# A change to a kernel

A Trainium2 kernel in raw Bass. Each change is traced through the code before it is run; then its result is given, and at the end why.

## The inputs

From the reference program:

~~~python
kernel_name = 'mk_xattn_ffn_d1_seqx_r8_d2ed59'
~~~

The reference program's inputs, by name, type and shape:

~~~text
x: float32 [8, 128, 256]
ctx_2048: float32 [8, 128, 256]
L0_xattn_Wq: float32 [256, 256]
L0_xattn_Wk: float32 [64, 256]
L0_xattn_Wv: float32 [64, 256]
L0_xattn_Wfc: float32 [256, 256]
L0_xattn_bfc: float32 [256]
L0_ffn_Wr: float32 [64, 256]
L0_ffn_router_bias: float32 [64]
L0_ffn_affinity: float32 [64, 4]
L0_ffn_te_W1: float32 [128, 256]
L0_ffn_te_b1: float32 [128]
L0_ffn_te_W2: float32 [4, 128]
L0_ffn_te_b2: float32 [4]
L0_ffn_Wg: float32 [64, 256, 64]
L0_ffn_Wu: float32 [64, 256, 64]
L0_ffn_Wd: float32 [64, 64, 256]
L0_ffn_Sg: float32 [2, 256, 256]
L0_ffn_Su: float32 [2, 256, 256]
L0_ffn_Sd: float32 [2, 256, 256]
~~~

## The kernel

This version passes the check below. Parts that the changes do not touch are left out, as marked.

~~~python
from contextlib import ExitStack
import concourse.bass as bass
# ... lines 3 to 8 stand in the diff
P = 128
B, T, D = 8, 128, 256
NC = D // P
HEADS, GROUPS = 32, 8
J = HEADS // GROUPS
HD = D // HEADS
STRIP = 32
SG = P // STRIP
NG = GROUPS // SG
E, F = 64, 64
TOPK = 4
H_SHARED = 256
N_SHARED = 2
ND = 4
TOK = B * T
HALF = TOK // 2
SHARED_UNITS = N_SHARED * H_SHARED // P
EXPERT_UNITS = E * F // P
UNITS = SHARED_UNITS + EXPERT_UNITS
EPS = 1e-5
# ... lines 29 to 34 stand in the diff
    with ExitStack() as stack:
        def sb(name, shape, dt=F32):
            return stack.enter_context(nc.sbuf_tensor(name, shape, dt))
        def sem(name):
            return stack.enter_context(nc.semaphore(name))
        bank = [stack.enter_context(nc.psum_tensor(f"bank{i}", [P, 512], F32)) for i in range(8)]
        S_ps, ST_ps, O_ps, MA, MB = bank[0:2], bank[2:4], bank[4:6], bank[6], bank[7]
        G_ps, U_ps = bank[0], bank[1]
        ACC = [bank[2:4], bank[4:6]]
        ident = sb("ident", [P, P])
        onesel_raw = sb("onesel_raw", [2 * HEADS, GROUPS * P])
        onesel = sb("onesel", [2 * HEADS, GROUPS * P], F32R)
        jmask = sb("jmask", [2 * HEADS, J])
        inv_t = sb("inv_t", [P, 2])
# ... lines 49 to 51 left out
        wr_n = sb("wr_n", [E, D])
        w1_n = sb("w1_n", [P, D])
        w2_n = sb("w2_n", [ND, P])
        aff_n = sb("aff_n", [E, ND])
        wqT = sb("wqT", [P, NC * D])
# ... lines 57 to 64 stand in the diff
        bfc_b = sb("bfc_b", [P, D])
        b1_c = sb("b1_c", [P, 1])
        b2_b = sb("b2_b", [B, ND])
        rbias_b = sb("rbias_b", [P, E])
# ... lines 69 to 80 stand in the diff
        krep = sb("krep", [P, GROUPS * STRIP], F32R)
        qT = [sb(f"qT{i}", [P, NG * J * T], F32R) for i in range(2)]
        kT = [sb(f"kT{i}", [P, NG * SG * T], F32R) for i in range(2)]
# ... lines 84 to 86 left out
        ml = sb("ml", [P, 2, HEADS, 2], F32R)
        Dm = sb("Dm", [2 * HEADS, J * T], F32R)
        Pr = [sb(f"Pr{g}", [P, J * T]) for g in range(GROUPS)]
        O_sb = [sb(f"O_sb{i}", [P, J * T]) for i in range(NG)]
# ... lines 91 to 97 stand in the diff
        h1T = sb("h1T", [P, B])
        td = sb("td", [B, ND])
        tdm = sb("tdm", [B, 1])
        tds = sb("tds", [B, 1])
        tdr = sb("tdr", [B, 1])
# ... lines 103 to 108 stand in the diff
        rep = sb("rep", [P, B, E + 8])
        sel = sb("sel", [P, B, E])
        lmax = sb("lmax", [P, B])
        ex = sb("ex", [P, B, E])
        z_all = sb("z_all", [P, B])
        z_top = sb("z_top", [P, B])
        cw = sb("cw", [P, B, E])
        cT = sb("cT", [E, TOK])
        raw = [sb(f"raw{i}", [P, 3 * D]) for i in range(2)]
        whi = [sb(f"whi{i}", [P, 3 * D], F32R) for i in range(2)]
        wlo = [sb(f"wlo{i}", [P, 3 * D], F32R) for i in range(2)]
        cb = [sb(f"cb{i}", [P, TOK]) for i in range(2)]
        sil = [sb(f"sil{i}", [P, HALF]) for i in range(2)]
        su = [sb(f"su{i}", [P, HALF]) for i in range(2)]
        hh = [sb(f"hh{i}", [P, HALF]) for i in range(2)]
        hhi = [sb(f"hhi{i}", [P, HALF], F32R) for i in range(2)]
        hlo = [sb(f"hlo{i}", [P, HALF], F32R) for i in range(2)]
        yT = sb("yT", [P, NC, TOK])
        y = sb("y", [P, B * D])
        NW = ["ident", "wq", "wkv", "onesel", "jmask", "wfc", "wr", "w1", "w2", "aff", "bfc", "b1", "b2", "rbias"]
        arrived = {n: sem(f"arrived_{n}") for n in NW}
        x_first, x_rest = sem("x_first"), sem("x_rest")
        ctx_arrived = [sem(f"ctx_arrived{i}") for i in range(2)]
        raw_in = [sem(f"raw_in{i}") for i in range(2)]
        cb_in = [sem(f"cb_in{i}") for i in range(2)]
        c_out = sem("c_out")
        y_out = sem("y_out")
# ... lines 136 to 153 stand in the diff
                return 0 <= k < B
            for n in range(FIRST_N, LOOP[0]):
                body(n, n % 2, has)
# ... lines 157 to 163 left out
        def wait(eng, s, value):
            if isinstance(value, int) and value <= 0:
                return
            eng.wait_ge(s, value)
        block = stack.enter_context(nc.Block())
        @block.sync
        def _(sp):
# ... lines 171 to 215 left out
            with sp.Fori(1, B // 2) as t:
                for i in range(2):
                    sp.wait_ge(pe_T1, 2 * t + i - 1)
                    sp.dma_start(ctx_in[i][:], ctx.rearrange("b p d -> (b p) d")[bass.ds((2 * t + i) * P, P), :])\
                      .then_inc(ctx_arrived[i], 16)
            for u in range(2, SHARED_UNITS):
                sp.wait_ge(g_wlo, u - 1)
                load_unit(u % 2, *shared(u))
# ... lines 224 to 230 stand in the diff
                load_combine(u % 2, u)
            with sp.Fori((SHARED_UNITS + 2) // 2, (UNITS) // 2) as t:
                u = 2 * t
                for i in range(2):
                    sp.wait_ge(g_wlo, u + i - 1)
# ... lines 236 to 290 left out
                u = 2 * t
                for i in range(2):
                    split(i, u + i, 24 * u + 48, True)
# ... lines 294 to 301 stand in the diff
                if has(n + 1):
                    k = n + 1
                    act.wait_ge(pe_QKT, 3 * k + 1)
                    wait(act, pe_ST, 8 * k - 8)
                    if isinstance(k, int) and k < 2:
                        act.wait_ge(g_zero, k + 1)
                    for s in range(SG):
                        last = nc.scalar.activation(
# ... lines 310 to 314 left out
                for g in range(GROUPS):
                    if has(n):
                        act.wait_ge(pe_ST, 8 * n + g + 1)
                        wait(act, pe_PV, 2 * n - 1 + g // SG)
                        nc.scalar.activation(Pr[g][:], ST_ps[g % 2][:], exp, scale=SCALE).then_inc(a_exp, 1)
                    if g == 0 and has(n - 1):
                        evac_O(n - 1, 1)
                    if g == 3 and has(n + 2):
                        k = n + 2
# ... lines 324 to 329 stand in the diff
                        nc.scalar.activation(attnT[:], MB[:, 0:D], copy).then_inc(a_attnT, 1)
                    if g == 5 and has(n + 2):
                        k = n + 2
                        act.wait_ge(pe_PJ, k + 1)
                        wait(act, pe_QKT, 3 * k)
# ... lines 335 to 341 left out
                        nc.scalar.activation(qv[:, :, 0:4:2, :],
                                             MA[:, 0:D].rearrange("p (h a d) -> p h a d", h=HEADS, a=1)
                                             .broadcast_to([P, HEADS, 2, HD]), copy).then_inc(a_qkv, 1)
                    if g == 6 and has(n):
                        evac_O(n, 0)
            def evac_O(k, G):
                act.wait_ge(pe_PV, 2 * k + G + 1)
# ... lines 349 to 362 stand in the diff
                for m in range(2):
                    s = slice(m * D, (m + 1) * D)
                    if pairs:
                        ins = nc.scalar.activation(whi[i][:, s].rearrange("p (c e f) -> p c e f", c=NC, e=2),
                                                   raw[i][:, s].rearrange("p (e c f) -> p c e f", c=NC, e=2), copy)
                    else:
                        ins = nc.scalar.activation(whi[i][:, s], raw[i][:, s], copy)
                ins.then_inc(a_whi, 1)
                wait(act, pe_D, 2 * u - 2)
                nc.scalar.activation(whi[i][:, 2 * D:], raw[i][:, 2 * D:], copy).then_inc(a_whi, 1)
            def silu(v, half):
                act.wait_ge(pe_G, v + 1)
                wait(act, v_su, v - 1)
                nc.scalar.activation(sil[half][:], G_ps[:], ACT.Silu).then_inc(a_sil, 1)
            def hidden_hi(v, half):
# ... lines 378 to 387 stand in the diff
                    silu(v, half)
                    if half == 0:
                        if u + 1 < SHARED_UNITS:
                            weights_hi(1 - u % 2, u + 1, 48 * ((u + 1) // 2 + 1), False)
# ... lines 392 to 401 stand in the diff
                u = 2 * t
                for i in range(2):
# ... lines 404 to 409 left out
            for u in range(UNITS - 2, UNITS):
                for half in range(2):
                    silu(2 * u + half, half)
                    if half == 0 and u + 1 < UNITS:
                        weights_hi(1, u + 1, 24 * (UNITS - 2) + 48, True)
                    hidden_hi(2 * u + half, half)
            act.wait_ge(pe_D, 2 * UNITS)
            for half in range(2):
# ... lines 418 to 461 stand in the diff
                                        AX_X, ALU.max).then_inc(v_max, 1)
            def normalise(k, G):
                src = (MA, MB)[G][:].rearrange("p (j s r) -> p j s r", j=J, s=SG)
                dve.wait_ge(pe_OT, 2 * k + G + 1)
                r = rec[:, G, :].rearrange("p (j s a) -> p j s a", j=J, a=1)
                nc.vector.reciprocal(r, src[:, :, :, HD:HD + 1]).then_inc(v_rec, 1)
                dve.wait_ge(v_rec, 2 * k + G + 1)
                wait(dve, pe_AT, k)
                nc.vector.tensor_tensor(attn[:, G * P:(G + 1) * P].rearrange("p (s j d) -> p j s d", s=SG, j=J),
# ... lines 471 to 476 stand in the diff
                    nc.vector.tensor_copy(qT[1 - odd][:, J * T:], MB[:]).then_inc(v_qT, 1)
# ... lines 478 to 490 stand in the diff
                        kv = krep[:].rearrange("p (g r d) -> p g r d", g=GROUPS, r=4)
                        nc.vector.tensor_tensor(kv[:, :, 2:4, :],
                                                MA[:, D:D + 64].rearrange("p (g a d) -> p g a d", g=GROUPS, a=1)
                                                .broadcast_to([P, GROUPS, 2, HD]), kv[:, :, 0:2, :].bitcast(F32), ALU.subtract)
# ... lines 495 to 507 left out
                if has(n - 1):
# ... lines 509 to 512 left out
                    row = xb_all[:, bass.ds(k * D, D)]
                    nc.vector.tensor_tensor(row, MB[:, 0:D], row, ALU.add).then_inc(v_x2, 1)
                if has(k1):
                    dve.wait_ge(pe_MT, k1 + 1)
                    wait(dve, pe_ST, 8 * k1)
                    if isinstance(k1, int) and k1 == 0:
                        dve.wait_ge(arrived["jmask"], 16)
                    nc.vector.tensor_tensor(Dm[:].rearrange("p (j t) -> p j t", j=J),
# ... lines 521 to 608 stand in the diff
                if n_cb is None:
                    wait(dve, v_hlo, v - 1)
                    nc.vector.tensor_tensor(hh[half][:], U_ps[:], sil[half][:], ALU.mult).then_inc(v_su, 1)
                    dve.wait_ge(v_su, v + 1)
                    nc.vector.engine_nop().then_inc(v_h, 1)
                else:
# ... lines 615 to 617 left out
                    nc.vector.tensor_tensor(hh[half][:], su[half][:], cb[i][:, half * HALF:(half + 1) * HALF],
                                            ALU.mult).then_inc(v_h, 1)
                dve.wait_ge(a_hhi, v + 1)
                nc.vector.tensor_tensor(hlo[half][:], hh[half][:], hhi[half][:].bitcast(F32), ALU.subtract).then_inc(v_hlo, 1)
            for v in range(2 * SHARED_UNITS):
# ... lines 623 to 629 stand in the diff
                    for half in range(2):
                        hidden(2 * (u + i) + half, half, i, 16 * (u - SHARED_UNITS) + 32)
            dve.wait_ge(pe_D, 2 * UNITS)
            for half in range(2):
                nc.vector.tensor_copy(yT[:, 1, half * HALF:(half + 1) * HALF], ACC[half][1][:]).then_inc(v_yT, 1)
# ... lines 635 to 639 left out
        def _(pe):
            mm = nc.tensor.matmul
            def turn(out_, in_):
                k = in_.shape[0]
                return nc.tensor.transpose(out_, in_, ident[0:k, 0:k])
# ... lines 645 to 659 left out
            for c in range(NC):
                last = turn(bank[2][:, NC * P + c * E:NC * P + (c + 1) * E], wr_n[:, c:D:NC])
            last.then_inc(pe_w, 1)
            for n_ in ("w1", "w2", "aff"):
                pe.wait_ge(arrived[n_], 16)
            for c in range(NC):
                turn(bank[3][:, c * P:(c + 1) * P], w1_n[:, c:D:NC])
            turn(bank[3][:, NC * P:NC * P + ND], w2_n[:])
# ... lines 668 to 674 stand in the diff
                def scores_by_query(i):
                    k, G, o = n + 1, i // J, 1 - odd
                    if i == 0:
                        pe.wait_ge(a_kT, k + 1)
                        pe.wait_ge(a_qT, k + 1)
# ... lines 680 to 683 left out
                    if i > 1:
                        pe.wait_ge(v_max, 8 * k + i - 1)
                    mm(S_ps[i % 2][:], qT[o][:, i * T:(i + 1) * T], kT[o][:, G * SG * T:(G + 1) * SG * T],
                       start=True, stop=True).then_inc(pe_S, 1)
                def scores_by_key(g):
# ... lines 689 to 694 stand in the diff
                    mm(ST_ps[g % 2][:], onesel[:, g * P:(g + 1) * P], Dm[:], start=False, stop=True).then_inc(pe_ST, 1)
                def values(k, par, G):
                    pe.wait_ge(g_V, k + 1)
                    pe.wait_ge(a_exp, 8 * k + SG * G + SG)
                    wait(pe, a_O, 2 * k - 1 + G)
                    for s in range(SG):
                        g = SG * G + s
                        last = mm(O_ps[G][rows(s), :], Vw[par][:, g * STRIP:(g + 1) * STRIP], Pr[g][:], start=True, stop=True)
# ... lines 703 to 713 left out
                if has(n + 1):
# ... lines 715 to 717 left out
                    for G in range(NG):
                        last = turn(S_ps[0][:, G * T:(G + 1) * T], krep[:, G * P:(G + 1) * P].bitcast(F32))
# ... lines 720 to 723 left out
                for g in range(GROUPS):
                    if has(n):
                        scores_by_key(g)
                    if g == 0 and has(n + 1):
                        wait(pe, v_x2, n - 1)
                        query_operand(n + 1, 1)
                    if g == 1 and has(n - 1):
                        if has(n + 1):
                            pe.wait_ge(a_qT, n + 2)
                        heads_by_query(n - 1, 0)
                    if g == 2 and has(n - 1):
                        if has(n + 1):
                            pe.wait_ge(v_qT, n + 2)
                        else:
                            pe.wait_ge(v_x2, n - 1)
                        heads_by_query(n - 1, 1)
                    if g == 3 and has(n + 2):
# ... lines 741 to 744 left out
                        elif has(n + 1):
                            pe.wait_ge(v_qT, n + 2)
                        pe.wait_ge(v_xn, k + 1)
                        for c in range(NC):
                            turn(MB[:, c * T:(c + 1) * T], xn[:, c * P:(c + 1) * P])
# ... lines 750 to 755 stand in the diff
                            pe.wait_ge(a_xcT, n + 3)
                        for c in range(NC):
                            last = turn(MB[:, c * T:(c + 1) * T], attn[:, c * P:(c + 1) * P])
                        last.then_inc(pe_AT, 1)
# ... lines 760 to 766 stand in the diff
                        for c in range(NC):
                            mm(MA[:, 0:D], xcT[:, c * T:(c + 1) * T], wqT[:, c * D:(c + 1) * D], start=(c == 0), stop=(c == NC - 1))
                        for c in range(NC):
                            last = mm(MA[:, D:D + P], xcT[:, D + c * T:D + (c + 1) * T], wkvT[:, c * P:(c + 1) * P],
# ... lines 771 to 774 left out
                    if g == 7 and has(n - 1):
                        pe.wait_ge(a_attnT, n)
                        for c in range(NC):
                            last = mm(MB[:, 0:D], attnT[:, c * T:(c + 1) * T], wfcT[:, c * D:(c + 1) * D],
# ... lines 779 to 783 left out
                if has(n + 1):
                    k = n + 1
                    pe.wait_ge(v_ml, k + 1)
                    if isinstance(k, int) and k == 0:
# ... lines 788 to 806 stand in the diff
            def domains_logits():
# ... lines 808 to 827 stand in the diff
                    if b % (B // 2) == B // 2 - 1:
                        last.then_inc(pe_cT, 1)
            def product(out_, w_hi, w_lo, r_hi, r_lo, chunks, first, last_):
                n_ = 3 * len(chunks)
                i = 0
                for c in chunks:
                    for w, r in ((w_hi, r_hi), (w_hi, r_lo), (w_lo, r_hi)):
                        ins = mm(out_, w(c), r(c), start=(first and i == 0), stop=(last_ and i == n_ - 1))
                        i += 1
                return ins
            def gate_up(v, half, i):
                t = slice(half * HALF, (half + 1) * HALF)
                for m, (bank_, free, done) in enumerate(((G_ps, a_sil, pe_G), (U_ps, v_su, pe_U))):
                    wait(pe, free, v)
                    product(bank_[:], lambda c: whi[i][:, m * D + c * P:m * D + (c + 1) * P],
                            lambda c: wlo[i][:, m * D + c * P:m * D + (c + 1) * P],
                            lambda c: x2hi[:, c, t], lambda c: x2lo[:, c, t], range(NC), True, True).then_inc(done, 1)
            def down(v, half, i, first=False, last_=False):
                pe.wait_ge(v_hlo, v + 1)
                for dh in range(NC):
                    ins = product(ACC[half][dh][:], lambda c: whi[i][:, 2 * D + dh * P:2 * D + (dh + 1) * P],
# ... lines 849 to 862 stand in the diff
            def two_units(u, final=False):
                for i in range(2):
# ... lines 865 to 875 left out
            for q in range(4):
                if q >= 2:
                    pe.wait_ge(v_y, q - 1)
                for b in (2 * q, 2 * q + 1):
                    for dh in range(NC):
# ... lines 881 to 889 stand in the diff
def kernel(**inputs):
    import numpy as _np
# ... lines 892 to 896 left out
    rows = _np.arange(2 * HEADS)
# ... lines 898 to 906 left out
~~~

## The check

Each version is built for the chip and then run in the instruction-level simulator with its race detector on. The run must end, and the outputs must be finite and agree with the reference within bounds. A version can fail by a data race, a semaphore race, a deadlock, NaN or inf, wrong values, a read of memory that it has not written, or a refusal by the build. The simulator fills memory that was never written with NaN and refuses most reads of bytes that still belong to an earlier tile.

## Change 1, to the kernel above

~~~diff
--- before.py
+++ after.py
@@ -3,6 +3,7 @@
 from concourse import mybir
 F32 = mybir.dt.float32
 F32R = mybir.dt.float32r
+I32 = mybir.dt.int32
 ACT = mybir.ActivationFunctionType
 ALU = mybir.AluOpType
 AX_X = mybir.AxisListType.X
@@ -29,6 +30,15 @@
 SCALE = float(HD) ** -0.5
 GUARD = 1e-8
 FAR = 3.0e38
+GATE = ("logits without the domains' share", "domain logits", "their maximum", "domain logits less their maximum",
+        "one over the domains' sum", "half the domain shares", "shares by domain", "shares for every token",
+        "logits", "largest logit", "logits less their maximum", "logits with bias", "eight largest",
+        "four largest and fillers", "four largest struck out", "chosen", "sum of exp", "exp of the chosen",
+        "their sum", "guarded sum", "one over it", "combine weights", "combine weights by expert")
+LN_STEPS = 13
+ROOT_GUESS = float(0x5F375A86)
+def gate_step(name):
+    return GATE.index(name) + 1
 def build(nc, x, ctx, Wq, Wk, Wv, Wfc, bfc, Wr, rbias, aff, W1, b1, W2, b2, Wg, Wu, Wd, Sg, Su, Sd,
           ident_d, onesel_d, jmask_d, out):
     c_dram = nc.dram_tensor("combine_scratch", (E, TOK), F32, kind="Internal").ap()
@@ -57,8 +67,7 @@
         wfcT = sb("wfcT", [P, NC * D])
         wkvT = sb("wkvT", [P, NC * P])
         wrT = sb("wrT", [P, NC * E])
-        wrT_hi = sb("wrT_hi", [P, NC * E], F32R)
-        wrT_lo = sb("wrT_lo", [P, NC * E], F32R)
+        wrT_hl = sb("wrT_hl", [P, NC, 2, E], F32R)
         w1T = sb("w1T", [P, NC * P])
         w2T = sb("w2T", [P, ND])
         affT = sb("affT", [ND, E])
@@ -69,12 +78,11 @@
         x_all = sb("x_all", [P, B * D])
         ctx_in = [sb(f"ctx_in{i}", [P, D]) for i in range(2)]
         xb_all = sb("xb_all", [P, B * D])
-        stats = [sb(f"stats{i}", [P, B * 6]) for i in range(2)]
-        mv = [sb(f"mv{i}", [P, B * 2]) for i in range(2)]
-        var = [sb(f"var{i}", [P, B]) for i in range(2)]
-        std = [sb(f"std{i}", [P, B]) for i in range(2)]
-        rstd = [sb(f"rstd{i}", [P, B]) for i in range(2)]
-        newton = sb("newton", [P, B])
+        stats = sb("stats", [P, 2, 6])
+        mv = sb("mv", [P, 2, 2])
+        var = sb("var", [P, 2])
+        rstd = sb("rstd", [P, 2])
+        newton = sb("newton", [P, 2])
         xn = sb("xn", [P, D])
         xcT = sb("xcT", [P, 2 * D])
         qrep = sb("qrep", [P, HEADS * STRIP], F32R)
@@ -91,7 +99,7 @@
         rec = sb("rec", [P, NG, J * SG])
         attn = sb("attn", [P, D])
         attnT = sb("attnT", [P, D])
-        x2n = [sb(f"x2n{i}", [P, D]) for i in range(2)]
+        x2n = sb("x2n", [P, D])
         x2hi = sb("x2hi", [P, NC, TOK], F32R)
         x2lo = sb("x2lo", [P, NC, TOK], F32R)
         xmT = sb("xmT", [P, NC, B])
@@ -103,6 +111,7 @@
         tdn = sb("tdn", [B, ND])
         tdT = sb("tdT", [ND, B])
         tdb = sb("tdb", [ND, B * T])
+        lg_hi = sb("lg_hi", [P, B, E])
         lg = sb("lg", [P, B, E])
         lb = sb("lb", [P, B, E + 8])
         top = sb("top", [P, B, 8])
@@ -136,18 +145,17 @@
         pe_w = sem("pe_w")
         pe_T1, pe_PJ, pe_QKT, pe_S, pe_MT, pe_ST, pe_PV, pe_OT, pe_AT, pe_FC, pe_XT = (
             sem(f"pe_{n}") for n in ("T1", "PJ", "QKT", "S", "MT", "ST", "PV", "OT", "AT", "FC", "XT"))
-        pe_h1, pe_td, pe_tdT, pe_logits, pe_cT = (sem(f"pe_{n}") for n in ("h1", "td", "tdT", "logits", "cT"))
+        pe_lg, pe_h1, pe_td, pe_tdT, pe_dom, pe_cT = (sem(f"pe_{n}") for n in ("lg", "h1", "td", "tdT", "dom", "cT"))
         pe_G, pe_U, pe_D, pe_Y = (sem(f"pe_{n}") for n in ("G", "U", "D", "Y"))
-        a_w, a_std, a_xcT, a_qkv, a_kT, a_qT, a_exp, a_O, a_attnT, a_x2hi = (
-            sem(f"a_{n}") for n in ("w", "std", "xcT", "qkv", "kT", "qT", "exp", "O", "attnT", "x2hi"))
-        a_h1, a_td, a_ex, a_sil, a_hhi, a_whi, a_yT = (sem(f"a_{n}") for n in ("h1", "td", "ex", "sil", "hhi", "whi", "yT"))
-        (v_w, v_const, v_stat, v_ln, v_ln2, v_xn, v_lo, v_qT, v_max, v_mhi, v_ml, v_D, v_rec, v_norm, v_x2,
-         v_stat2, v_x2n, v_x2lo) = (
-            sem(f"v_{n}") for n in ("w", "const", "stat", "ln", "ln2", "xn", "lo", "qT", "max", "mhi", "ml",
-                                    "D", "rec", "norm", "x2", "stat2", "x2n", "x2lo"))
+        a_w, a_xcT, a_qkv, a_kT, a_qT, a_exp, a_O, a_attnT, a_x2hi = (
+            sem(f"a_{n}") for n in ("w", "xcT", "qkv", "kT", "qT", "exp", "O", "attnT", "x2hi"))
+        a_lg, a_h1, a_td, a_ex, a_sil, a_hhi, a_whi, a_yT = (sem(f"a_{n}") for n in ("lg", "h1", "td", "ex", "sil", "hhi", "whi", "yT"))
+        (v_w, v_const, v_ln, v_xn, v_lo, v_qT, v_max, v_mhi, v_ml, v_D, v_rec, v_norm, v_x2, v_x2n, v_x2lo) = (
+            sem(f"v_{n}") for n in ("w", "const", "ln", "xn", "lo", "qT", "max", "mhi", "ml", "D", "rec", "norm",
+                                    "x2", "x2n", "x2lo"))
         v_gate, v_su, v_h, v_hlo, v_yT, v_y = (sem(f"v_{n}") for n in ("gate", "su", "h", "hlo", "yT", "y"))
         g_const, g_zero, g_xb, g_V, g_wlo = (sem(f"g_{n}") for n in ("const", "zero", "xb", "V", "wlo"))
-        FIRST_N, LAST_N = -2, B
+        FIRST_N, LAST_N = -2, B + 1
         LOOP = (2, 6)
         def iterations(eng, body):
             def has(k):
@@ -224,7 +232,7 @@
             for u in range(SHARED_UNITS, SHARED_UNITS + 2):
                 wait(sp, g_wlo, u - 1)
                 load_unit(u % 2, *experts(u))
-            sp.wait_ge(v_gate, GATE_STEPS)
+            sp.wait_ge(v_gate, gate_step("combine weights by expert"))
             sp.dma_start(c_dram, cT[:]).then_inc(c_out, 16)
             sp.wait_ge(c_out, 16)
             for u in range(SHARED_UNITS, SHARED_UNITS + 2):
@@ -294,8 +302,6 @@
         @block.scalar
         def _(act):
             copy, exp = ACT.Copy, ACT.Exp
-            act.wait_ge(v_ln, 1)
-            nc.scalar.activation(std[0][:], var[0][:], ACT.Sqrt).then_inc(a_std, 1)
             act.wait_ge(pe_w, 2)
             nc.scalar.activation(wfcT[:], bank[1][:], copy).then_inc(a_w, 1)
             def body(n, odd, has):
@@ -324,6 +330,12 @@
                         act.wait_ge(pe_T1, k + 1)
                         wait(act, pe_PJ, k)
                         nc.scalar.activation(xcT[:], MB[:], copy).then_inc(a_xcT, 1)
+                    if g == 4 and has(n - 2):
+                        k = n - 2
+                        act.wait_ge(pe_XT, k + 1)
+                        nc.scalar.activation(xmT[:, :, bass.ds(k, 1)], MA[:, D:D + NC].rearrange("p (c a) -> p c a", a=1), copy)
+                        nc.scalar.activation(x2hi[:, :, bass.ds(k * T, T)], MA[:, 0:D].rearrange("p (c t) -> p c t", c=NC),
+                                             copy).then_inc(a_x2hi, 1)
                     if g == 4 and has(n - 1):
                         act.wait_ge(pe_AT, n)
                         wait(act, pe_FC, n - 1)
@@ -349,14 +361,6 @@
                 wait(act, pe_OT, 2 * k - 1 + G)
                 nc.scalar.activation(O_sb[G][:], O_ps[G][:], copy).then_inc(a_O, 1)
             iterations(act, body)
-            act.wait_ge(v_ln2, 1)
-            nc.scalar.activation(std[1][:], var[1][:], ACT.Sqrt).then_inc(a_std, 1)
-            for k in range(B):
-                m = bank[k % 4]
-                act.wait_ge(pe_XT, k + 1)
-                nc.scalar.activation(xmT[:, :, k:k + 1], m[:, D:D + NC].rearrange("p (c a) -> p c a", a=1), copy)
-                nc.scalar.activation(x2hi[:, :, k * T:(k + 1) * T], m[:, 0:D].rearrange("p (c t) -> p c t", c=NC),
-                                     copy).then_inc(a_x2hi, 1)
             def weights_hi(i, u, n_raw, pairs):
                 act.wait_ge(raw_in[i], n_raw)
                 wait(act, pe_U, 2 * u - 2)
@@ -378,10 +382,14 @@
                 act.wait_ge(v_h, v + 1)
                 wait(act, pe_D, v - 1)
                 nc.scalar.activation(hhi[half][:], hh[half][:], copy).then_inc(a_hhi, 1)
-            weights_hi(0, 0, 48, False)
+            for i in range(2):
+                act.wait_ge(pe_lg, i + 1)
+                nc.scalar.activation(lg_hi[:, i * B // 2:(i + 1) * B // 2, :],
+                                     ACC[1][i][:].rearrange("p (b m e) -> p b m e", b=B // 2, m=2)[:, :, 0, :], copy).then_inc(a_lg, 1)
             act.wait_ge(pe_h1, 1)
             act.wait_ge(arrived["b1"], 16)
             nc.scalar.activation(h1T[:], MA[:, 0:B], ACT.Gelu, bias=b1_c[:, 0:1]).then_inc(a_h1, 1)
+            weights_hi(0, 0, 48, False)
             for u in range(SHARED_UNITS):
                 for half in range(2):
                     v = 2 * u + half
@@ -392,10 +400,10 @@
                         else:
                             weights_hi(0, u + 1, 24 * (u + 1) + 48, True)
                     if v == 1:
-                        act.wait_ge(v_gate, 3)
+                        act.wait_ge(v_gate, gate_step("domain logits less their maximum"))
                         nc.scalar.activation(td[:], td[:], exp, accum_out=tds[:, 0:1]).then_inc(a_td, 1)
-                    if v == 4:
-                        act.wait_ge(v_gate, GATE_EX)
+                    if v == 3:
+                        act.wait_ge(v_gate, gate_step("logits less their maximum"))
                         nc.scalar.activation(ex[:], ex[:], exp).then_inc(a_ex, 1)
                     hidden_hi(v, half)
             with act.Fori((SHARED_UNITS) // 2, (UNITS - 2) // 2) as t:
@@ -418,44 +426,41 @@
                 nc.scalar.activation(yT[:, 0, half * HALF:(half + 1) * HALF], ACC[half][0][:], copy).then_inc(a_yT, 1)
         @block.vector
         def _(dve):
-            nc.vector.memset(td[:], 0.0)
+            nc.vector.memset(mv[:], 1.0).then_inc(v_const, 1)
             dve.wait_ge(pe_w, 1)
             for cG in range(NC * NG):
                 nc.vector.tensor_copy(wqT[:, cG * P:(cG + 1) * P].rearrange("p (j s d) -> p j s d", j=J, s=SG),
                                       bank[0][:, cG * P:(cG + 1) * P].rearrange("p (s j d) -> p j s d", j=J, s=SG))
             dve.wait_ge(pe_w, 3)
             nc.vector.tensor_copy(wkvT[:], bank[2][:, 0:NC * P]).then_inc(v_w, 1)
-            dve.wait_ge(arrived["onesel"], 16)
-            nc.vector.tensor_copy(onesel[:], onesel_raw[:]).then_inc(v_const, 1)
-            def aggregate(i, done):
-                for b in range(B):
-                    last = nc.vector.bn_aggr(mv[i][:, 2 * b:2 * b + 2], stats[i][:, 6 * b:6 * b + 6])
-                last.then_inc(done, 1)
-                dve.wait_ge(done, B + 1)
-            def inverse_deviation(i, done):
-                v = mv[i][:].rearrange("p (b m) -> p b m", m=2)[:, :, 1]
-                nc.vector.tensor_scalar(var[i][:], v, EPS, None, ALU.add).then_inc(done, 1)
-                dve.wait_ge(a_std, i + 1)
-                nc.vector.reciprocal(rstd[i][:], std[i][:]).then_inc(done, 1)
-                dve.wait_ge(done, 2)
-                nc.vector.tensor_tensor(newton[:], rstd[i][:], rstd[i][:], ALU.mult).then_inc(done, 1)
-                dve.wait_ge(done, 3)
-                nc.vector.tensor_tensor(newton[:], newton[:], var[i][:], ALU.mult).then_inc(done, 1)
-                dve.wait_ge(done, 4)
-                nc.vector.tensor_scalar(newton[:], newton[:], -0.5, 1.5, ALU.mult, ALU.add).then_inc(done, 1)
-                dve.wait_ge(done, 5)
-                nc.vector.tensor_tensor(rstd[i][:], rstd[i][:], newton[:], ALU.mult).then_inc(done, 1)
-                dve.wait_ge(done, 6)
-            def layernorm(i, src, k, dst, done):
-                nc.vector.tensor_scalar(dst, src, mv[i][:, bass.ds(2 * k, 1)], rstd[i][:, bass.ds(k, 1)],
-                                        ALU.subtract, ALU.mult).then_inc(done, 1)
-            dve.wait_ge(x_first, 16)
-            dve.wait_ge(x_rest, 16)
-            for b in range(B):
-                nc.vector.bn_stats(stats[0][:, 6 * b:6 * b + 6], x_all[:, b * D:(b + 1) * D]).then_inc(v_stat, 1)
-            dve.wait_ge(v_stat, B)
-            aggregate(0, v_stat)
-            inverse_deviation(0, v_ln)
+            dve.wait_ge(v_const, 1)
+            def deviations(n, has):
+                done = [LN_STEPS * (n - FIRST_N)]
+                def step(ins):
+                    done[0] = done[0] + 1
+                    ins.then_inc(v_ln, 1)
+                    dve.wait_ge(v_ln, done[0])
+                sides = [(i, k, rows) for i, k, rows in ((0, n + 2, x_all), (1, n - 2, xb_all)) if has(k)]
+                for i, k, rows in sides:
+                    if i == 1:
+                        dve.wait_ge(v_x2, k + 1)
+                    dve.wait_ge(x_first if isinstance(k, int) and k == 0 else x_rest, 16)
+                    last = nc.vector.bn_stats(stats[:, i, :], rows[:, bass.ds(k * D, D)])
+                step(last)
+                dve.wait_ge(v_const, 1)
+                for i, k, rows in sides:
+                    last = nc.vector.bn_aggr(mv[:, i, :], stats[:, i, :])
+                step(last)
+                step(nc.vector.tensor_scalar(var[:], mv[:, :, 1], EPS, None, ALU.add))
+                step(nc.vector.tensor_scalar(rstd[:].bitcast(I32), var[:].bitcast(I32), -0.5, ROOT_GUESS, ALU.mult, ALU.add))
+                for _ in range(3):
+                    step(nc.vector.scalar_tensor_tensor(out=newton[:], in0=rstd[:], scalar=-0.5, in1=rstd[:],
+                                                        op0=ALU.mult, op1=ALU.mult))
+                    step(nc.vector.tensor_tensor(newton[:], newton[:], var[:], ALU.mult))
+                    step(nc.vector.scalar_tensor_tensor(out=rstd[:], in0=newton[:], scalar=1.5, in1=rstd[:],
+                                                        op0=ALU.add, op1=ALU.mult))
+            def layernorm(i, src, dst, done):
+                nc.vector.tensor_scalar(dst, src, mv[:, i, 0:1], rstd[:, i:i + 1], ALU.subtract, ALU.mult).then_inc(done, 1)
             def maximum(k, par, g):
                 dve.wait_ge(pe_S, 8 * k + g + 1)
                 nc.vector.tensor_reduce(mx[par][:, J * g:J * g + J], S_ps[g % 2][:].rearrange("p (j t) -> p j t", j=J),
@@ -471,6 +476,7 @@
                                         src[:, :, :, 0:HD], r.broadcast_to([P, J, SG, HD]), ALU.mult).then_inc(v_norm, 1)
             def body(n, odd, has):
                 k1 = n + 1
+                deviations(n, has)
                 if has(k1):
                     dve.wait_ge(pe_QKT, 3 * k1 + 3)
                     wait(dve, pe_ST, 8 * k1 - 8)
@@ -478,13 +484,22 @@
                 if has(n + 2):
                     k = n + 2
                     wait(dve, pe_T1, k)
-                    layernorm(0, x_all[:, bass.ds(k * D, D)], k, xn[:], v_xn)
+                    layernorm(0, x_all[:, bass.ds(k * D, D)], xn[:], v_xn)
+                if has(n - 2):
+                    k = n - 2
+                    wait(dve, pe_XT, k)
+                    layernorm(1, xb_all[:, bass.ds(k * D, D)], x2n[:], v_x2n)
                 for g in range(GROUPS):
                     if has(k1):
                         for i in SCORES_AT[g]:
                             maximum(k1, 1 - odd, i)
                     if g in (1, 2) and has(n - 1):
                         normalise(n - 1, g - 1)
+                    if g == 4 and has(n - 2):
+                        k = n - 2
+                        dve.wait_ge(a_x2hi, k + 1)
+                        nc.vector.tensor_tensor(x2lo[:, :, bass.ds(k * T, T)], MA[:, 0:D].rearrange("p (c t) -> p c t", c=NC),
+                                                x2hi[:, :, bass.ds(k * T, T)].bitcast(F32), ALU.subtract).then_inc(v_x2lo, 1)
                     if g == 5 and has(n + 2):
                         k = n + 2
                         dve.wait_ge(a_qkv, k + 1)
@@ -521,88 +536,84 @@
                                             S_ps[1][0:2 * HEADS, 0:T].rearrange("p (a t) -> p a t", a=1).broadcast_to([2 * HEADS, J, T]),
                                             jmask[:].rearrange("p (j a) -> p j a", a=1).broadcast_to([2 * HEADS, J, T]),
                                             ALU.mult).then_inc(v_D, 1)
-                if has(n - 1):
-                    dve.wait_ge(v_x2, n)
-                    nc.vector.bn_stats(stats[1][:, bass.ds(6 * (n - 1), 6)], row).then_inc(v_stat2, 1)
                 if isinstance(n, int) and n == -2:
+                    dve.wait_ge(arrived["onesel"], 16)
+                    nc.vector.tensor_copy(onesel[:], onesel_raw[:]).then_inc(v_const, 1)
                     nc.vector.tensor_copy(wrT[:], bank[2][:, NC * P:NC * P + NC * E]).then_inc(v_w, 1)
                     dve.wait_ge(v_w, 2)
-                    nc.vector.tensor_copy(wrT_hi[:], wrT[:]).then_inc(v_w, 1)
+                    w = wrT[:].rearrange("p (c e) -> p c e", c=NC)
+                    nc.vector.tensor_copy(wrT_hl[:, :, 0, :], w).then_inc(v_w, 1)
                     dve.wait_ge(v_w, 3)
-                    nc.vector.tensor_tensor(wrT_lo[:], wrT[:], wrT_hi[:].bitcast(F32), ALU.subtract).then_inc(v_w, 1)
+                    nc.vector.tensor_tensor(wrT_hl[:, :, 1, :], w, wrT_hl[:, :, 0, :].bitcast(F32), ALU.subtract).then_inc(v_w, 1)
                     dve.wait_ge(pe_w, 4)
                     nc.vector.tensor_copy(w1T[:], bank[3][:, 0:NC * P])
                     nc.vector.tensor_copy(w2T[:], bank[3][:, NC * P:NC * P + ND])
                     nc.vector.tensor_copy(affT[:], bank[3][0:ND, NC * P + 64:NC * P + 64 + E]).then_inc(v_w, 1)
             iterations(dve, body)
-            dve.wait_ge(v_stat2, B)
-            aggregate(1, v_stat2)
-            inverse_deviation(1, v_ln2)
-            def x2_low(k):
-                dve.wait_ge(a_x2hi, k + 1)
-                t = slice(k * T, (k + 1) * T)
-                nc.vector.tensor_tensor(x2lo[:, :, t], bank[k % 4][:, 0:D].rearrange("p (c t) -> p c t", c=NC),
-                                        x2hi[:, :, t].bitcast(F32), ALU.subtract).then_inc(v_x2lo, 1)
-            for k in range(B):
-                wait(dve, pe_XT, k - 1)
-                layernorm(1, xb_all[:, k * D:(k + 1) * D], k, x2n[k % 2][:], v_x2n)
-                if k >= 1:
-                    x2_low(k - 1)
-            x2_low(B - 1)
-            steps = [0]
-            def step(ins):
-                steps[0] += 1
+            steps = []
+            def step(name, ins):
+                steps.append(name)
                 ins.then_inc(v_gate, 1)
-                dve.wait_ge(v_gate, steps[0])
+                dve.wait_ge(v_gate, gate_step(name))
+            def logits_sum():
+                for i in range(2):
+                    b = slice(i * B // 2, (i + 1) * B // 2)
+                    dve.wait_ge(a_lg, i + 1)
+                    last = nc.vector.tensor_tensor(lg[:, b, :], ACC[1][i][:].rearrange("p (b m e) -> p b m e", b=B // 2, m=2)[:, :, 1, :],
+                                                   lg_hi[:, b, :], ALU.add)
+                step("logits without the domains' share", last)
             def domains_in():
                 dve.wait_ge(pe_td, 1)
                 dve.wait_ge(arrived["b2"], 16)
-                step(nc.vector.tensor_tensor(td[:], MB[0:B, 0:ND], b2_b[:], ALU.add))
-                step(nc.vector.tensor_reduce(tdm[:], td[:], AX_X, ALU.max))
-                step(nc.vector.tensor_scalar(td[:], td[:], tdm[:, 0:1], None, ALU.subtract))
+                step("domain logits", nc.vector.tensor_tensor(td[:], MB[0:B, 0:ND], b2_b[:], ALU.add))
+                step("their maximum", nc.vector.tensor_reduce(tdm[:], td[:], AX_X, ALU.max))
+                step("domain logits less their maximum", nc.vector.tensor_scalar(td[:], td[:], tdm[:, 0:1], None, ALU.subtract))
             def domains_out():
                 dve.wait_ge(a_td, 1)
-                step(nc.vector.reciprocal(tdr[:], tds[:]))
-                step(nc.vector.tensor_scalar(tdn[:], td[:], tdr[:, 0:1], 0.5, ALU.mult, ALU.mult))
+                step("one over the domains' sum", nc.vector.reciprocal(tdr[:], tds[:]))
+                step("half the domain shares", nc.vector.tensor_scalar(tdn[:], td[:], tdr[:, 0:1], 0.5, ALU.mult, ALU.mult))
             def domains_spread():
                 dve.wait_ge(pe_tdT, 1)
-                step(nc.vector.tensor_copy(tdT[:], MA[0:ND, 0:B]))
-                step(nc.vector.tensor_copy(tdb[:].rearrange("p (b t) -> p b t", b=B),
-                                           tdT[:].rearrange("p (b a) -> p b a", a=1).broadcast_to([ND, B, T])))
+                step("shares by domain", nc.vector.tensor_copy(tdT[:], MA[0:ND, 0:B]))
+                step("shares for every token", nc.vector.tensor_copy(
+                    tdb[:].rearrange("p (b t) -> p b t", b=B), tdT[:].rearrange("p (b a) -> p b a", a=1).broadcast_to([ND, B, T])))
+            def logits_whole():
+                dve.wait_ge(pe_dom, 1)
+                dve.wait_ge(arrived["rbias"], 16)
+                step("logits", nc.vector.tensor_tensor(lg[:], MB[:].rearrange("p (b e) -> p b e", b=B), lg[:], ALU.add))
+                step("largest logit", nc.vector.tensor_reduce(lmax[:], lg[:], AX_X, ALU.max))
+                step("logits less their maximum", nc.vector.tensor_tensor(
+                    ex[:], lg[:], lmax[:].rearrange("p (b a) -> p b a", a=1).broadcast_to([P, B, E]), ALU.subtract))
             def top_experts():
-                dve.wait_ge(pe_logits, 1)
-                dve.wait_ge(arrived["rbias"], 16)
-                src = MB[:].rearrange("p (b e) -> p b e", b=B)
                 dve.wait_ge(g_const, 5)
-                nc.vector.tensor_copy(lg[:], src)
-                step(nc.vector.tensor_tensor(lb[:, :, 0:E], src,
-                                             rbias_b[:].rearrange("p (a e) -> p a e", a=1).broadcast_to([P, B, E]), ALU.add))
-                step(nc.vector.tensor_reduce(lmax[:], lg[:], AX_X, ALU.max))
-                step(nc.vector.tensor_tensor(ex[:], lg[:], lmax[:].rearrange("p (b a) -> p b a", a=1).broadcast_to([P, B, E]),
-                                             ALU.subtract))
+                step("logits with bias", nc.vector.tensor_tensor(
+                    lb[:, :, 0:E], lg[:], rbias_b[:].rearrange("p (a e) -> p a e", a=1).broadcast_to([P, B, E]), ALU.add))
                 for b in range(B):
                     ins = nc.vector.max(top[:, b, :], lb[:, b, 0:E])
-                step(ins)
-                step(nc.vector.memset(top[:, :, TOPK:8], FAR))
+                step("eight largest", ins)
+                step("four largest and fillers", nc.vector.memset(top[:, :, TOPK:8], FAR))
                 for b in range(B):
                     ins = nc.vector.match_replace(rep[:, b, :], top[:, b, :], lb[:, b, :], -FAR)
-                step(ins)
-                step(nc.vector.tensor_tensor(sel[:], rep[:, :, 0:E], lb[:, :, 0:E], ALU.not_equal))
+                step("four largest struck out", ins)
+                step("chosen", nc.vector.tensor_tensor(sel[:], rep[:, :, 0:E], lb[:, :, 0:E], ALU.not_equal))
             def combine():
                 dve.wait_ge(a_ex, 1)
-                step(nc.vector.tensor_reduce(z_all[:], ex[:], AX_X, ALU.add))
-                step(nc.vector.tensor_tensor(ex[:], ex[:], sel[:], ALU.mult))
-                step(nc.vector.tensor_reduce(z_top[:], ex[:], AX_X, ALU.add))
-                step(nc.vector.scalar_tensor_tensor(out=z_all[:], in0=z_all[:], scalar=GUARD, in1=z_top[:],
-                                                    op0=ALU.mult, op1=ALU.add))
-                step(nc.vector.reciprocal(z_top[:], z_all[:]))
-                step(nc.vector.tensor_tensor(cw[:], ex[:], z_top[:].rearrange("p (b a) -> p b a", a=1).broadcast_to([P, B, E]),
-                                             ALU.mult))
+                step("sum of exp", nc.vector.tensor_reduce(z_all[:], ex[:], AX_X, ALU.add))
+                step("exp of the chosen", nc.vector.tensor_tensor(ex[:], ex[:], sel[:], ALU.mult))
+                step("their sum", nc.vector.tensor_reduce(z_top[:], ex[:], AX_X, ALU.add))
+                step("guarded sum", nc.vector.scalar_tensor_tensor(out=z_all[:], in0=z_all[:], scalar=GUARD, in1=z_top[:],
+                                                                   op0=ALU.mult, op1=ALU.add))
+                step("one over it", nc.vector.reciprocal(z_top[:], z_all[:]))
+                step("combine weights", nc.vector.tensor_tensor(
+                    cw[:], ex[:], z_top[:].rearrange("p (b a) -> p b a", a=1).broadcast_to([P, B, E]), ALU.mult))
             def combine_by_expert():
                 for i, m in enumerate((MA, MB)):
                     dve.wait_ge(pe_cT, i + 1)
-                    step(nc.vector.tensor_copy(cT[:, i * HALF:(i + 1) * HALF], m[0:E, :]))
-            gate = {0: domains_in, 1: domains_out, 2: domains_spread, 3: top_experts, 4: combine, 6: combine_by_expert}
+                    last = nc.vector.tensor_copy(cT[:, i * HALF:(i + 1) * HALF], m[0:E, :])
+                step("combine weights by expert", last)
+            logits_sum()
+            gate = {0: domains_in, 1: domains_out, 2: domains_spread, 3: logits_whole, 4: top_experts, 5: combine,
+                    6: combine_by_expert}
             def hidden(v, half, i, n_cb):
                 dve.wait_ge(pe_U, v + 1)
                 dve.wait_ge(a_sil, v + 1)
@@ -623,7 +634,7 @@
                 if v in gate:
                     gate[v]()
                 hidden(v, v % 2, 0, None)
-            assert steps[0] == GATE_STEPS, steps
+            assert tuple(steps) == GATE, steps
             with dve.Fori((SHARED_UNITS) // 2, (UNITS) // 2) as t:
                 u = 2 * t
                 for i in range(2):
@@ -668,7 +679,6 @@
             turn(bank[3][0:ND, NC * P + 64:NC * P + 64 + E], aff_n[:]).then_inc(pe_w, 1)
             pe.wait_ge(v_w, 1)
             pe.wait_ge(a_w, 1)
-            pe.wait_ge(v_const, 1)
             def rows(s):
                 return slice(s * STRIP, (s + 1) * STRIP)
             def body(n, odd, has):
@@ -689,6 +699,8 @@
                     G = g // SG
                     if g == 0:
                         pe.wait_ge(v_D, n + 1)
+                        if isinstance(n, int) and n == 0:
+                            pe.wait_ge(v_const, 2)
                     wait(pe, a_exp, 8 * n + g - 1)
                     mm(ST_ps[g % 2][:], kT[odd][:, g * T:(g + 1) * T], qT[odd][:, G * J * T:(G + 1) * J * T],
                        start=True, stop=False)
@@ -750,6 +762,18 @@
                         for c in range(NC):
                             last = turn(MB[:, D + c * T:D + (c + 1) * T], ctx_in[odd][:, c * P:(c + 1) * P])
                         last.then_inc(pe_T1, 1)
+                    if g == 4 and has(n - 2):
+                        k = n - 2
+                        pe.wait_ge(v_x2n, k + 1)
+                        if isinstance(k, int) and k == 0:
+                            pe.wait_ge(g_const, 4)
+                        if has(n - 1):
+                            pe.wait_ge(v_norm, 2 * (n - 1) + 1)
+                        for c in range(NC):
+                            turn(MA[:, c * T:(c + 1) * T], x2n[:, c:D:NC])
+                        for c in range(NC):
+                            last = mm(MA[:, D + c:D + c + 1], x2n[:, c:D:NC], inv_t[:, 0:1], start=True, stop=True)
+                        last.then_inc(pe_XT, 1)
                     if g == 4 and has(n - 1):
                         pe.wait_ge(v_norm, 2 * n)
                         if has(n + 2):
@@ -760,7 +784,9 @@
                     if g == 5 and has(n + 2):
                         k = n + 2
                         pe.wait_ge(a_xcT, k + 1)
-                        if has(n - 1):
+                        if has(n - 2):
+                            pe.wait_ge(v_x2lo, n - 1)
+                        elif has(n - 1):
                             pe.wait_ge(v_norm, 2 * (n - 1) + 1)
                         elif has(n + 1):
                             pe.wait_ge(a_qT, n + 2)
@@ -788,19 +814,18 @@
                         pe.wait_ge(g_const, 3)
                     turn(S_ps[1][:, 0:T], ml[:].rearrange("p z h a -> p (z h a)").bitcast(F32)).then_inc(pe_MT, 1)
             iterations(pe, body)
-            for k in range(B):
-                m = bank[k % 4]
-                pe.wait_ge(v_x2n, k + 1)
-                pe.wait_ge(g_const, 4)
-                wait(pe, v_x2lo, k - 3)
-                for c in range(NC):
-                    turn(m[:, c * T:(c + 1) * T], x2n[k % 2][:, c:D:NC])
-                for c in range(NC):
-                    last = mm(m[:, D + c:D + c + 1], x2n[k % 2][:, c:D:NC], inv_t[:, 0:1], start=True, stop=True)
-                last.then_inc(pe_XT, 1)
-            def domains_hidden():
+            def logits():
                 pe.wait_ge(v_x2lo, B)
                 pe.wait_ge(v_w, 5)
+                for b in range(B):
+                    o = ACC[1][b // (B // 2)][:, (b % (B // 2)) * 2 * E:(b % (B // 2) + 1) * 2 * E]
+                    parts = [(c, xs) for c in range(NC) for xs in (x2hi, x2lo)]
+                    for i, (c, xs) in enumerate(parts):
+                        last = mm(o, xs[:, c, b * T:(b + 1) * T], wrT_hl[:, c].rearrange("p m e -> p (m e)"),
+                                  start=(i == 0), stop=(i == len(parts) - 1))
+                    if b % (B // 2) == B // 2 - 1:
+                        last.then_inc(pe_lg, 1)
+            def domains_hidden():
                 for c in range(NC):
                     last = mm(MA[:, 0:B], w1T[:, c * P:(c + 1) * P], xmT[:, c, :], start=(c == 0), stop=(c == NC - 1))
                 last.then_inc(pe_h1, 1)
@@ -808,20 +833,15 @@
                 pe.wait_ge(a_h1, 1)
                 mm(MB[0:B, 0:ND], h1T[:], w2T[:], start=True, stop=True).then_inc(pe_td, 1)
             def domains_turn():
-                pe.wait_ge(v_gate, 5)
+                pe.wait_ge(v_gate, gate_step("half the domain shares"))
                 turn(MA[0:ND, 0:B], tdn[:]).then_inc(pe_tdT, 1)
-            def logits():
-                pe.wait_ge(v_gate, 7)
+            def domains_share():
+                pe.wait_ge(v_gate, gate_step("shares for every token"))
                 for b in range(B):
-                    o = MB[:, b * E:(b + 1) * E]
-                    t = slice(b * T, (b + 1) * T)
-                    parts = [(c, xs, ws) for c in range(NC) for xs in (x2hi, x2lo) for ws in (wrT_hi, wrT_lo)]
-                    for i, (c, xs, ws) in enumerate(parts):
-                        mm(o, xs[:, c, t], ws[:, c * E:(c + 1) * E], start=(i == 0), stop=False)
-                    last = mm(o, tdb[:, t], affT[:], start=False, stop=True)
-                last.then_inc(pe_logits, 1)
+                    last = mm(MB[:, b * E:(b + 1) * E], tdb[:, b * T:(b + 1) * T], affT[:], start=True, stop=True)
+                last.then_inc(pe_dom, 1)
             def combine_turn():
-                pe.wait_ge(v_gate, GATE_CW)
+                pe.wait_ge(v_gate, gate_step("combine weights"))
                 for b in range(B):
                     m = (MA, MB)[b // (B // 2)]
                     last = turn(m[0:E, (b % (B // 2)) * T:(b % (B // 2) + 1) * T], cw[:, b, :])
@@ -849,14 +869,17 @@
                                   lambda c: wlo[i][:, 2 * D + dh * P:2 * D + (dh + 1) * P],
                                   lambda c: hhi[half][:], lambda c: hlo[half][:], range(1), first, last_)
                 ins.then_inc(pe_D, 1)
+            logits()
             domains_hidden()
-            gate = {0: domains_logits, 1: domains_turn, 2: logits, 5: combine_turn}
+            gate = {0: domains_logits, 1: domains_turn, 2: domains_share, 5: combine_turn}
             for v in range(2 * SHARED_UNITS):
                 u, half = divmod(v, 2)
                 if half == 0:
                     pe.wait_ge(g_wlo, u + 1)
                 gate_up(v, half, u % 2)
                 if v >= 1:
+                    if v == 2:
+                        pe.wait_ge(v_gate, gate_step("logits without the domains' share"))
                     down(v - 1, 1 - half, (v - 1) // 2 % 2, first=(v - 1 < 2))
                 if v in gate:
                     gate[v]()
@@ -881,9 +904,6 @@
                         last = turn(bank[q % 2][:, (b % 2) * D + dh * P:(b % 2) * D + (dh + 1) * P],
                                     yT[:, dh, b * T:(b + 1) * T])
                 last.then_inc(pe_Y, 1)
-GATE_EX = 10
-GATE_CW = 20
-GATE_STEPS = 22
 _INS = ["x", "ctx_2048", "L0_xattn_Wq", "L0_xattn_Wk", "L0_xattn_Wv", "L0_xattn_Wfc", "L0_xattn_bfc", "L0_ffn_Wr",
         "L0_ffn_router_bias", "L0_ffn_affinity", "L0_ffn_te_W1", "L0_ffn_te_b1", "L0_ffn_te_W2", "L0_ffn_te_b2",
         "L0_ffn_Wg", "L0_ffn_Wu", "L0_ffn_Wd", "L0_ffn_Sg", "L0_ffn_Su", "L0_ffn_Sd"]
~~~

### Trace

**1. Hunks in order.**
- I32, the `GATE` names, `LN_STEPS = 13`, `ROOT_GUESS` and `gate_step` are added.
- `wrT_hi`/`wrT_lo` become `wrT_hl [P, NC, 2, E]`.
- The LayerNorm buffers shrink to two columns, `std` goes, and `x2n` becomes one buffer. `lg_hi` is new.
- Semaphores: `pe_lg`, `pe_dom`, `a_lg` come in. `a_std`, `v_stat`, `v_ln2`, `v_stat2`, `pe_logits` go. `LAST_N` becomes `B + 1`.
- SP waits by step name.
- ACT: the Sqrts go, x2hi moves to g == 4 reading MA, and `lg_hi` copies are added.
- DVE: `deviations` runs each iteration, LayerNorm 2 and x2lo move into the loop, and the gate is reordered.
- PE: the x2 transposes move into g == 4 on MA (bank 6), `logits` goes to `ACC[1]` (banks 4, 5), and the domain share goes to MB.

**2. Iteration range.** The old last trip needed `has(n - 1)` with n - 1 = 7, so the old `LAST_N = 8` was inclusive. Now n runs to 9 and n - 2 reaches 7. `for n in range(FIRST_N, LOOP[0])` gives integer n from -2 to 1. `LOOP = (2, 6)` is the rolled part, and 6 to 9 are integers again.

**3. `v_ln` count.** One step for bn_stats, one for bn_aggr, one for `var`, one for the guess, and 3 × 3 = 9 make 13 = `LN_STEPS`. At n = -2 the base is 0, at n = -1 it is 13, at n = 9 it is 143. Side 0 exists for n ≤ 5 and side 1 for n ≥ 2, so `last` is always bound. The count holds.

**4. First reads in `deviations`.** At n = -2 only side 0 exists, yet `var` reads `mv[:, :, 1]` for both. `memset(mv[:], 1.0)` fills it and `v_const >= 1` is waited, so side 1 is 1 + EPS. For side 1, `v_x2 >= k + 1` is reached at the end of iteration k + 1 = n - 1 on the same engine. This closes.

**5. Values of the root.** The guess is -0.5·bits + 0x5F375A86, computed in fp32. Bits near 1e9 round to tens of units, harmless beside a guess off by some 3%. The loop forms -0.5·r·r, times var, then (that + 1.5)·r, which is Newton's step. Three steps take 3e-2 to about 2e-3, then 5e-6, then below fp32 rounding. The immediates are fp32 on the Vector engine by the Trainium skill's page on DVE scalar operands. The values are right.

**6. `x2n` with one buffer.** DVE waits `pe_XT >= k` before overwriting it, and PE has finished block k - 1 by then. PE waits `v_x2n >= k + 1`. Closed.

**7. `inv_t` before its first read by the new matmul.** The wait is `if isinstance(k, int) and k == 0: pe.wait_ge(g_const, 4)`. Block k = 0 comes at n = 2, inside the rolled loop, so k is not an int and the wait is not emitted. The first integer k is 4. Is the write ordered otherwise? PE has waited `g_V >= 1` in `values(0, ...)` by then. If the fourth constant precedes V on GpSimd, that orders it. The GpSimd code is left out, so this stays a weak suspicion.

**8. MA inside iteration n, steady part.** At g == 1 PE writes `heads_by_query(n - 1, 0)`. At g == 4 it waits `v_norm >= 2(n - 1) + 1`, so DVE has read those heads, then writes x2. At g == 5 it waits `v_x2lo >= n - 1`, which is block n - 2, and DVE waited `a_x2hi` before that subtraction. So both readers are done before the projections overwrite MA. For n = 2 the value is 1, correct.

**9. MA when g == 5 no longer runs (n ≥ 6).** The `v_x2lo` wait sits under `has(n + 2)`, so it vanishes at n = 6, 7, 8, 9. Who orders DVE's read of MA before PE's next write of MA?
- n = 6 reads block 4. The next MA write is heads (6, 0) at n = 7, g == 1. At the end of n = 6, PE waits `v_ml >= 8` under `has(n + 1)`. The v_ml statement is left out, but it needs all eight maxima of block 7, which appear to run past g == 4. Probably closed.
- n = 7 reads block 5 at DVE's g == 4: `tensor_tensor(x2lo[...], MA[:, 0:D]..., ...)`, giving `v_x2lo = 6`. The next MA write is heads (7, 0) at n = 8, g == 1.

**10. PE's waits between those two accesses.** After the x2 transposes at n = 7, PE waits `v_norm >= 14` (from DVE's g == 2, before its g == 4 read). It then waits `a_attnT >= 7`, plus `a_exp`, `g_V`, `a_O` in the values. `has(8)` is false, so the `v_ml` wait, the operands and the maxima are gone. At n = 8, g == 0 does nothing for `has(n + 1)`. At g == 1 the guard is `if has(n + 1): pe.wait_ge(a_qT, n + 2)`, also skipped. `v_x2 >= 7` is waited only at g == 2, after the write.

**11. Could an ACT semaphore carry the order?** `heads_by_query(7, 0)` must wait for O_sb of block 7, group 0, which is `a_O` from ACT's g == 6 at n = 7. That comes after ACT's own x2hi read, so ACT's read is covered. In iteration 7, ACT waits only on `pe_*` values after g == 4. Those PE instructions wait on nothing DVE increments after its g == 4. So `a_O` says nothing about x2lo. The body of `heads_by_query` is left out, but it is unchanged. Formerly MA's last reader there was normalise (6, 0), covered by `v_norm >= 14`, so no later DVE wait was needed in it. The read of bank 6 by DVE and the write by PE are unordered. The Trainium skill's PSUM page says the hardware does not arbitrate such a pair on one bank and quadrant.

**12. n = 8 to n = 9.** The x2 write of block 7 waits `v_x2n >= 8`, issued after x2lo of block 6 on DVE's strict FIFO. Closed. `logits` waits `v_x2lo >= 8` before MA is used again.

**13. Tail.** `ACC[1]` is O_ps, last read by evac (7, 1), which heads (7, 1) had to await. Each logits group finishes before the next one starts in its bank. The m = 0 and m = 1 halves add to the four products. `down` on `ACC[1]` begins at v == 2, behind gate step 1. `td` is now written whole by the first domain step, so the lost memset leaves nothing unwritten.

**14. Gate counts.** 1, then 2–4, 5–6, 7–8, 9–11, 12–16, 17–22, 23 match the 23 names in order. ACT's exp at v == 3 waits 11, done by DVE before its hidden(3). PE's `domains_share` at v == 2 waits 8, done in DVE's v = 2. No cycle appears. `onesel` is converted at n = -2 and PE waits `v_const >= 2` at n = 0.

**15. Weighing.** Arithmetic, counts and waits for progress hold. The found fault is DVE's read of MA for block 5 at n = 7 against PE's transposes into MA at n = 8, with every printed wait absent or too early. The missing `g_const` wait is a second, weaker candidate of the same kind. In time DVE is probably long finished, so values would be fine, but a detector that asks for ordering should report a data race. What remains open is a wait in the left-out lines.

Verdict before the run: it fails with a data race (chance of passing: 35 in 100).

### Result

The version failed with a data race.

~~~text
PsumBankConflict: PSUM bank conflict (core 0): PE WRITE(bank6) and the earlier DVE READ(bank6) both use PSUM bank 6, partitions 0-31, and nothing orders them: the earlier instruction is DVE instruction #317 and engine PE is only synchronized with DVE instructions through #316.
Prior Instruction I-1650 : DVE TensorTensor wait:S[a_x2hi]>=6 out=[dt.float32r@x2lo_set+640:[[2048, 128], [1024, 2], [1, 128]]] in=[dt.float32@bank6_set:[[512, 128], [1, 256]], dt.float32@x2hi_set+640:[[2048, 128], [1024, 2], [1, 128]]] op=AluOpType.subtract  update:S[v_x2lo]++1
Current Instruction I-2678 :  PE Matmult wait:S[a_O]>=15 out=[dt.float32@bank6_set:[[512, 128], [1, 128]]] in=[dt.float32@ident_set:[[128, 128], [1, 128]], dt.float32@O_sb0_set:[[512, 128], [1, 128]]] start_tensor_calc=True stop_tensor_calc=True is_transpose=True tile_size=(128, 128) tile_position=(0, 0) 
~~~

## Trying a fix

Steps 9 to 11 found this. Bank 6 is MA; DVE #317, waiting `a_x2hi` 6, is block 5's x2lo subtraction at n = 7. PE's I-2678, reading `O_sb0` after `a_O` 15, is `heads_by_query(7, 0)` at n = 8. PE stands at DVE #316.

~~~diff
--- before.py
+++ after.py
@@ -743,4 +743,6 @@
                         if has(n + 1):
                             pe.wait_ge(a_qT, n + 2)
+                        else:
+                            pe.wait_ge(v_x2lo, n - 2)
                         heads_by_query(n - 1, 0)
                     if g == 2 and has(n - 1):
~~~

The new branch runs at n = 7 and 8, waiting for `v_x2lo` 5 and 6, the subtractions of blocks 4 and 5 made one trip earlier. Those need only earlier PE work, so no cycle appears. At n = 9 `v_x2n` already orders MA. Execution had passed n = 2, which eases the `inv_t` doubt. The unrun gate and product tail could still hide a value or ordering fault; its counts and bank uses hold on paper. Chance of passing: 82 in 100.

The patched version passed the check.

The pass confirms that a wait for `v_x2lo >= 6` at n = 8 gives the missing order, and the patch cures the fault. At n = 7 the same branch waits for 5, which the left-out `v_ml` lines likely imply already; no run tested that trip alone. All of the change is kept, and heads (7, 0) may no longer overlap that subtraction. The patched version was not run on a chip.

## Why change 1 failed

When one engine reads a PSUM bank and quadrant and another engine writes it later, semaphores must order the write after the read, directly or through other engines. The message reports a pair that nothing orders, and the Trainium skill's page on PSUM says that the hardware does not arbitrate such a pair. Before the change the x2 transposes ran after the loop, in `bank[k % 4]` with `wait(pe, v_x2lo, k - 3)`, and never used bank 6. On a chip an overlap would raise `PSUM_COLLISION`; whether it occurs depends on timing, since PE does much work in between.

The trace in hindsight. Steps 9 to 11 decided it. Step 9's closing of n = 6 rested on the left-out `v_ml` lines. The failing run raised nothing for that pair before the reported one, which fits, and the patched version also waits for `v_x2lo >= 5` there.

Step 7's doubt about `inv_t` and `g_const` rested on left-out GpSimd code. The failing run went past that read at n = 2 without a report about it. The patched version keeps the guard `isinstance(k, int) and k == 0` and passed, so the check found no fault in that read, though the printed lines do not show what orders it. Step 12 closed n = 9 by `v_x2n >= 8`, and the patched version passed with no further wait there.

To carry over. When a new reader of a PSUM bank is moved into a software-pipelined loop, check each drain iteration for the next writer's wait. A wait placed under `has(n + 2)` or `has(n + 1)` disappears there while the read under `has(n - 2)` still runs.
